# A change to a kernel

A Trainium2 kernel in Tile. Each change is traced through the code before it is run; then its result is given, and at the end why.

## The inputs

From the reference program:

~~~python
kernel_name = 'mk_macaron_d4_jaxref_r8_82cc13'
~~~

The reference program's inputs, by name, type and shape:

~~~text
L0_attn_x: float32 [2, 512, 256]
L0_attn_q_w: float32 [256, 256]
L0_attn_k_w: float32 [256, 256]
L0_attn_v_w: float32 [256, 256]
L0_attn_g_w: float32 [256, 256]
L0_attn_out_w: float32 [256, 256]
L0_attn_fc1_w: float32 [256, 1024]
L0_attn_fc1_b: float32 [1024]
L0_attn_fc2_w: float32 [1024, 256]
L0_attn_fc2_b: float32 [256]
L0_attn_retn_norm_w: float32 [256]
L0_attn_final_norm_w: float32 [256]
L0_ffn_wg_router: float32 [32, 256]
L0_ffn_w_gate: float32 [32, 256, 176]
L0_ffn_w_up: float32 [32, 256, 176]
L0_ffn_w_down: float32 [32, 176, 256]
L0_ffn_ws_gate: float32 [256, 352]
L0_ffn_ws_up: float32 [256, 352]
L0_ffn_ws_down: float32 [352, 256]
L1_attn_Wq: float32 [256, 256]
L1_attn_bq: float32 [256]
L1_attn_Wk: float32 [256, 256]
L1_attn_bk: float32 [256]
L1_attn_Wv: float32 [256, 256]
L1_attn_bv: float32 [256]
L1_attn_Wo: float32 [256, 256]
L1_attn_bo: float32 [256]
L1_attn_Wi: float32 [256, 1]
L1_attn_bi: float32 [1]
L1_ffn_weight: float32 [256, 256]
L1_ffn_bias: float32 [256]
L2_attn_W_in: float32 [256, 1288]
L2_attn_conv_w: float32 [768, 4]
L2_attn_conv_b: float32 [768]
L2_attn_dt_bias: float32 [8]
L2_attn_A_log: float32 [8]
L2_attn_D_param: float32 [8]
L2_attn_norm_w: float32 [512]
L2_attn_W_out: float32 [512, 256]
L2_ffn_wg: float32 [256, 8]
L2_ffn_W: float32 [8, 256, 256]
L2_ffn_b: float32 [8, 256]
L3_attn_in_proj_w: float32 [256, 8512]
L3_attn_conv_w: float32 [4352, 4]
L3_attn_conv_b: float32 [4352]
L3_attn_dt_bias: float32 [64]
L3_attn_A_log: float32 [64]
L3_attn_D_param: float32 [64]
L3_attn_norm_w: float32 [4096]
L3_attn_out_proj_w: float32 [4096, 256]
L3_ffn_gate_w: float32 [8, 256]
L3_ffn_w1: float32 [8, 256, 176]
L3_ffn_w2: float32 [8, 176, 256]
L3_ffn_w3: float32 [8, 256, 176]
L3_ffn_sw1: float32 [256, 176]
L3_ffn_sw2: float32 [176, 256]
L3_ffn_sw3: float32 [256, 176]
~~~

## The kernel

This version passes the check below. Parts that the changes do not touch are left out, as marked.

~~~python
from contextlib import ExitStack, contextmanager, nullcontext
from functools import partial
from itertools import groupby
import numpy as np
import concourse.bass as bass
import concourse.tile as tile
from concourse import mybir
F32 = mybir.dt.float32
AF = mybir.ActivationFunctionType
ALU = mybir.AluOpType
AX = mybir.AxisListType
I32 = mybir.dt.int32
PSUM = bass.MemoryType.PSUM
DRAM = bass.MemoryType.DRAM
P = 128
B, S, D = 2, 512, 256
T = B * S
NC = T // P
# ... lines 19 to 24 left out
def _const_array():
    p = np.arange(P)[:, None]
    f = np.arange(P)[None, :]
    parts = {
        "ident": (p == f),
        "le": np.concatenate([p <= f, np.ones((P, S - P), bool)], 1),
        "gt": (p > f),
        "lt": (p < f),
        "hm": (p // DH == np.arange(8)[None, :]),
        "desc": np.broadcast_to(8 - np.arange(8)[None, :], (P, 8)),
        "jrow": np.broadcast_to(np.arange(S)[None, :], (P, S)),
        "icol": np.arange(NC)[None, :] * P + p,
        "before": np.concatenate([np.ones((P, S - P)), p > f, np.zeros((P, S - P))], 1),
        "weight": np.where(p == P - 1, 1.0 + S - P, 1.0),
        "own": (p // 16 % 2 == np.arange(2)[None, :]),
        "own4": (p // 8 % 4 == np.arange(4)[None, :]),
    }
    at, out = 0, []
    for k, v in parts.items():
        v = np.asarray(v, np.float32)
        _CST[k] = (at, v.shape[1])
        at += v.shape[1]
        out.append(v)
    return np.ascontiguousarray(np.concatenate(out, 1))
def _retention_tables():
    angle = (1.0 / 10000.0 ** np.linspace(0.0, 1.0, DH // 2)).astype(np.float32)
    ang = (np.arange(S, dtype=np.float32)[:, None] * np.repeat(angle, 2)[None, :]).astype(np.float64)
    sin, cos = np.sin(ang), np.cos(ang)
    sign = np.where(np.arange(DH) % 2 == 0, -1.0, 1.0)
    i = np.arange(S, dtype=np.float64)[:, None]
    decay = np.log(1.0 - 2.0 ** (-5.0 - np.arange(NH, dtype=np.float64)))[None, :]
    norm = np.sqrt(np.cumsum(np.exp(i * decay), 0))
    qf = np.exp(i * decay) / norm
    kf = np.exp(-i * decay) * DH**-0.5
    tabs = []
    for base in (cos, sin * sign):
        rows = [(base[:, None, :] * g[:, :, None]).reshape(S, D) for g in (qf, kf)]
        tabs.append(np.concatenate(rows, 1))
    t = np.stack(tabs, 1).reshape(CB, P, 2, 2 * D).transpose(1, 0, 2, 3)
    return np.ascontiguousarray(t.reshape(P, -1), np.float32)
_const_array()
class Carve:
    def __init__(self, *flats):
        self.flats, self.at, self.made = flats, [0] * len(flats), {}
    def tile(self, shape, dtype, name):
        if name not in self.made:
            n = int(np.prod(shape[1:]))
            i = next(i for i, f in enumerate(self.flats) if self.at[i] + n <= f.shape[1])
            t = self.flats[i][: shape[0], self.at[i] : self.at[i] + n]
            self.at[i] += n
            if len(shape) == 3:
                t = t.rearrange("p (a b) -> p a b", b=shape[2])
            self.made[name] = t
        return self.made[name]
class Route:
    def __init__(self, net, sb, xT, xn, pre, names, E, F, K, FS, PER, tiles, cap, r, scores, scale):
# ... lines 81 to 86 stand in the diff
        self.rows = net.dram.tile([r * T, D], F32, name=f"rows{net.calls}")
        self.rv = self.rows.rearrange("(c p n) d -> c p n d", p=P, n=r)
        self.tv = self.table[:, :D].rearrange("(b c p) d -> b p c d", p=P, b=B)
        self.m = sb.tile([P, NC], F32, name="m")
        self.s = sb.tile([P, NC, E], F32, name="lg")
        self.mask = sb.tile([P, NC, E], F32, name="tk_mask")
        self.router, self.shared = a[pre + names[0]], [a[pre + n] for n in names[4:]] + [FS]
        self.turned, self.scored, self.chosen = set(), set(), set()
        self.blocks, self.scales = None, {}
    def load(self):
        self.w = self.sb.tile([self.E, D], F32, name="router")
        self.net.nc.sync.dma_start(self.w, self.router)
    def weights(self, psum):
# ... lines 100 to 109 stand in the diff
        self.net.centre(self.xns[c], c, *self.scales.pop(c))
    def norm(self, c):
        self.measure(c)
        self.centre(c)
    def turn(self, c, psum):
        pt = psum.tile([P, KD, P], F32, tag="mm", name="pt_r")
        for k in range(KD):
            self.net.nc.tensor.transpose(pt[:, k, :], self.xns[c][:, k * P : (k + 1) * P], self.net.ident)
        self.net.nc.scalar.copy(self.xT[:, :, c * P : (c + 1) * P], pt)
    def logit(self, c, psum):
        ps = psum.tile([P, self.E], F32, tag="mm", name="ps_lg")
        for k in range(KD):
            self.net.nc.tensor.matmul(
                ps, self.xT[:, k, c * P : (c + 1) * P], self.rT[:, k, :], start=(k == 0), stop=(k == KD - 1)
            )
        self.net.nc.vector.tensor_copy(self.s[:, c, :], ps)
        self.turned.add(c // CB)
    def score(self, b):
        if b not in self.scored:
            self.scored.add(b)
            bs = slice(b * CB, (b + 1) * CB)
            self.scores(self.s[:, bs], self.m[:, bs])
    def choose(self, b):
        if b not in self.chosen:
            self.chosen.add(b)
            bs = slice(b * CB, (b + 1) * CB)
            self.net.topk(self.sb, self.mask[:, bs], self.s[:, bs], self.E, self.K, b)
    def store(self, b, engine):
        engine.dma_start(self.tv[b], self.xn[b])
class Net:
    def __init__(self, ctx, tc, a, out):
        self.ctx, self.tc, self.nc, self.a, self.out = ctx, tc, tc.nc, a, out
        self.keep = ctx.enter_context(tc.tile_pool(name="keep", bufs=1))
        self.wpool = ctx.enter_context(tc.tile_pool(name="weights", bufs=5))
        self.dram = ctx.enter_context(tc.tile_pool(name="hbm", bufs=1, space=DRAM))
        self.turn, self.calls = 0, 0
        self.route = self.late = None
        self.pending = {}
        self.ahead = None
        nc = self.nc
        self.x = self.keep.tile([P, NC, D], F32, name="x")
        for b in range(B):
            nc.sync.dma_start(
                self.x[:, b * CB : (b + 1) * CB, :], a["L0_attn_x"][b].rearrange("(c p) d -> p c d", p=P)
            )
        n = sum(v[1] for v in _CST.values())
        cst = self.keep.tile([P, n], F32, name="cst")
        at = sum(_CST[k][1] for k in ("ident", "le"))
        nc.scalar.dma_start(cst[:, :at], a["cst"][:, :at])
        nc.scalar.dma_start(cst[:, at:], a["cst"][:, at:])
# ... lines 160 to 206 left out
    def settle(self, b, n=CB, psum=None):
        parts = self.pending.get(b, [])
        while len(parts) > CB - n:
            parts.pop(0)(psum)
        if not parts:
# ... lines 212 to 271 left out
    def layernorm_T(self, es, psum):
        xT, self.turned = self.turned, None
        early = xT is not None
        if self.late:
            xT = self.lateT
        elif not early:
            xT = es.enter_context(self.tc.tile_pool(name="xT", bufs=1)).tile([P, KD, T], F32, name="xT")
        p = es.enter_context(self.tc.tile_pool(name="ln", bufs=1))
        made = {}
        def normed():
            return self.laten if self.late else p.tile([P, CB, D], F32, tag="xn", name="xn")
        def measure(b):
            made[b] = self.scales(p, b)
# ... lines 285 to 288 left out
        def row(b):
            if b == 0 and early:
# ... lines 291 to 294 left out
            measure(b)
# ... lines 296 to 317 left out
        return xT, row, measure, norm, turn
# ... lines 319 to 326 left out
    def topk(self, pool, out, s, e, k, b):
# ... lines 328 to 334 left out
        thr = m8[:, :, k - 1 : k].to_broadcast([P, CB, e])
# ... lines 336 to 341 left out
        nc.vector.tensor_tensor(cum, cum, need.unsqueeze(2).to_broadcast([P, CB, e]), ALU.is_le)
# ... lines 343 to 412 left out
    def comb_transposed(self, pool, psum, comb, groups):
        ct = pool.tile([8, groups, T], F32, name="combT")
# ... lines 415 to 423 left out
    def slots(self, sb, tp, psM, mask, e, cap, r):
# ... lines 425 to 437 left out
        nc.vector.tensor_tensor(row, row, first.unsqueeze(2).to_broadcast([P, NC, e]), ALU.add)
# ... lines 439 to 441 left out
        nc.vector.scalar_tensor_tensor(keep, pos[:, :NC, :], float(cap), mask, ALU.is_lt, ALU.mult)
# ... lines 443 to 452 left out
    def slot_lists(self, sb, tp, bank, hl, row, r, e0, hi, pad, tag=None):
        nc = self.nc
        LO, CT = 32, 32
# ... lines 456 to 502 left out
        parts = [partial(low, j) for j in range(LO)] + [partial(high, j) for j in range(hi)] + [meet]
        return {e0 + i: (get, put, i * nt) for i in range(G)}, parts
    def experts_sparse(self, ew, ps, xes, table, rows, lists, w, ex, f, tiles, beside=(), ahead=4, wp=None, done=None):
# ... lines 506 to 510 left out
        def load(e):
            t = wp.tile([P, 2 * (KD * f + D)], F32, tag="wo", name="wo") if wp else self.w("we")
            wgu = t[:, : 2 * KD * f].rearrange("p (n k f) -> p n k f", k=KD, n=2)
            wd = t[:FH, 2 * KD * f : 2 * KD * f + 2 * D].rearrange("p (q d) -> p q d", q=2)
            nc.sync.dma_start(wgu[:, 0], g[e].rearrange("(p k) f -> p k f", k=KD))
            nc.sync.dma_start(wgu[:, 1], up[e].rearrange("(p k) f -> p k f", k=KD))
            nc.sync.dma_start(wd, down[e].rearrange("(p q) d -> p q d", q=2))
            self.loaded.append(self.last_on("SP"))
            return wgu, wd
        def gather(n, e, js):
            xe = xes[n % len(xes)]
            get, _, at = lists[e]
            for i, j in enumerate(js):
                nc.gpsimd.indirect_dma_start(
# ... lines 525 to 528 left out
                    bounds_check=T - 1,
# ... lines 530 to 566 left out
        def down_(n, e, js, hT, wd):
# ... lines 568 to 573 left out
                        py[:, i, :], hT[:, q, i * P : (i + 1) * P], wd[:, q, :], start=(q == 0), stop=(q == 1)
                    )
            self.evac(y, py)
            _, put, at = lists[e]
            for i, j in enumerate(js):
                put_rows = nc.gpsimd.indirect_dma_start(
                    rows,
                    bass.IndirectOffsetOnAxis(put[:, at + j : at + j + 1], 0),
                    y[:, i, :],
                    None,
                    bounds_check=last,
                    oob_is_err=False,
                )
                for other in self.puts:
                    self.tc.declare_no_dep(put_rows.ins, other.ins, reason="no two slots have one row")
                for other in self.taken:
                    self.tc.declare_no_dep(put_rows.ins, other, reason="lower ranks than this expert can have")
                self.puts.append(put_rows)
            if done and js[-1] == tiles[-1]:
                done(e)
        units = [(e, tiles[i : i + 2]) for e in ex for i in range(0, len(tiles), 2)]
        N = len(units)
        st, held = {}, {}
        def fetch(n):
            e, js = units[n]
            if e not in held:
                held[e] = load(e)
            st[n] = [held[e], gather(n, e, js)]
        for n in range(min(ahead, N)):
            fetch(n)
        for n in range(N + 2):
            if n + ahead < N:
                fetch(n + ahead)
            if n < N and n != 1:
                st[n].append(turn_x(n, st[n][1], len(units[n][1])))
            if 0 <= n - 2 < N:
                st[n - 2].append(turn_h(n - 2, st[n - 2][3], len(units[n - 2][1])))
            if 0 <= n - 1 < N:
                (wgu, _), xe, xeT = st[n - 1][:3]
                e, js = units[n - 1]
                st[n - 1].append(hidden(n - 1, e, xe, xeT, wgu, len(js)))
            if n == 1 and n < N:
                st[n].append(turn_x(n, st[n][1], len(units[n][1])))
            if 0 <= n - 2 < N:
                down_(n - 2, *units[n - 2], st[n - 2][4], st[n - 2][0][1])
                del st[n - 2]
            for _ in range(min(4, len(beside))):
                beside.pop(0)()
    def moe(self, pre, names, E, F, K, FS, PER, tiles, cap, r, scores, scale):
# ... lines 623 to 629 stand in the diff
            xes = [lists.tile([P, 2, RW], F32, name=f"xe{i}") for i in range(6)]
            for t in xes:
                nc.gpsimd.memset(t, 0.0)
            with ExitStack() as fs:
                psA = fs.enter_context(tc.tile_pool(name="f0a", bufs=2, space=PSUM))
                psM = fs.enter_context(tc.tile_pool(name="f0m", bufs=4, space=PSUM))
                psL = fs.enter_context(tc.tile_pool(name="f0l", bufs=2, space=PSUM))
                work = fs.enter_context(tc.tile_pool(name="f0w", bufs=2))
                sb = fs.enter_context(tc.tile_pool(name="f0", bufs=1))
                with tc.tile_pool(name="ln", bufs=1) as lp:
                    new = route is None
                    if new:
                        xT = sb.tile([P, KD, T], F32, name="xT")
                        xn = [lp.tile([P, CB, D], F32, name=f"xn{b}") for b in range(B)]
                        route = Route(self, sb, xT, xn, pre, names, E, F, K, FS, PER, tiles, cap, r, scores, scale)
                        route.load()
                        route.weights(psM)
                    xT, s, m, mask, table, rows = route.xT, route.s, route.m, route.mask, route.table, route.rows
                    tail = {}
                    left = [b for b in range(B) if b not in route.turned]
                    with self.in_order(tail, ("PE", "Activation")):
                        if left:
                            self.warm(psM, 4)
                        for b in left:
                            self.layernorm(lp, route.xn[b], b, *self.scales(lp, b))
                            for k in range(KD):
                                self.transpose_tokens(route.xn[b], xT, psM, b, k)
                            self.logits(s[:, b * CB : (b + 1) * CB], psM, xT, route.rT, E, b)
                        normed = self.last_on("Pool")
                        for b in range(B):
# ... lines 660 to 665 stand in the diff
                    with tc.issue_after(normed):
                        for c in range(NC):
                            nc.gpsimd.dma_start(route.rv[c, :, :K, :], zero.unsqueeze(1).to_broadcast([P, K, D]))
                    normed = self.last_on("Pool")
# ... lines 670 to 676 stand in the diff
                    lists, sb, lambda: psL.tile([P, S], F32, tag="mm", name="ps_sl"), hl, row, r, 0, HI, PAD
                )
                for f in parts:
                    f()
                nc.vector.tensor_tensor(s, s, mask, ALU.mult)
                nc.vector.tensor_reduce(m, s, AX.X, ALU.add)
                nc.vector.tensor_scalar(m, m, 1e-20, None, ALU.add)
                nc.vector.reciprocal(m, m)
                nc.vector.tensor_scalar(m, m, scale, None, ALU.mult)
                nc.vector.tensor_tensor(s, s, m.unsqueeze(2).to_broadcast([P, NC, E]), ALU.mult)
                nc.scalar.dma_start(table[:, D:].rearrange("(c p) e -> p c e", p=P), s)
                blocks = route.blocks or self.load_shared(sg, su, sd, FS)
                with tc.issue_after(tail["PE"]) if left else nullcontext():
                    for half in range(B):
                        self.shared_unit(work, psA, psM, xT, blocks, half, 0.5)
                over = lists.tile([1, 1], I32, name="over")
                nc.vector.tensor_scalar(over, full[0:1, :], float(len(tiles) * P), None, ALU.is_gt)
            ew = es.enter_context(tc.tile_pool(name="f0e", bufs=1))
            with tc.tile_pool(name="f0p", bufs=1, space=PSUM) as psE:
                self.puts, self.loaded, self.taken = [], [], []
                sums = {}
                tv = route.rows.rearrange("(c p n) d -> n p c d", p=P, n=r)
                def take(j):
                    if j == 0:
                        t = sums["of"]
                    else:
                        t = ew.tile([P, NC, D], F32, name="yr")
                    nc.sync.dma_start(t, tv[j])
                    self.taken.append(self.last_on("SP"))
                    for c in range(0, NC if j else 0, 2):
                        ac = sums["of"][:, c : c + 2, :]
                        nc.vector.tensor_tensor(ac, ac, t[:, c : c + 2, :], ALU.add)
                def done(e):
                    j = e - (E - K)
                    if j == 0:
                        sums["of"] = self.w("sums")[:, : NC * D].rearrange("p (c d) -> p c d", d=D)
                    if 0 <= j < early:
                        take(j)
                beside = []
                for e0 in range(G, E, G):
                    more, parts = self.slot_lists(
                        ew, ew, lambda: psE.tile([P, S], F32, tag="ps_ye1", name="ps_sl"), hl, row, r, e0, HI, PAD
                    )
                    where.update(more)
                    beside += parts
                args = (table, rows), ((wg, wu, wd), list(range(E)), F)
                self.experts_sparse(ew, psE, xes, *args[0], where, *args[1], tiles, beside, done=done)
            self.prepare_next([normed] * new + [self.loaded[E // 4]] * (self.calls <= 2))
            with tc.tile_pool(name="f0q", bufs=1, space=PSUM) as psE:
                some = nc.values_load(over[0:1, 0:1], min_val=0, max_val=1)
                wp = es.enter_context(tc.tile_pool(name="f0o", bufs=3))
                with tc.If(some > 0):
                    rest = list(range(len(tiles), -(-cap // P)))
                    where = {}
                    with tc.tile_pool(name="f0r", bufs=1) as rp:
                        for e0 in range(0, E, P // (4 * PER)):
                            more, parts = self.slot_lists(
                                wp,
                                rp,
                                lambda: psE.tile([P, S], F32, tag="ps_ye1", name="ps_sl"),
                                hl, row, r, e0, 4 * PER, 4 * PER, "o",
                            )
                            where.update(more)
                            for f in parts:
                                f()
                    self.taken = []
                    self.experts_sparse(ew, psE, xes, *args[0], where, *args[1], rest, ahead=0, wp=wp)
                    for j in range(early):
                        take(j)
        for c in range(0, NC, 2):
            xc = self.x[:, c : c + 2, :]
            nc.vector.tensor_tensor(xc, xc, sums["of"][:, c : c + 2, :], ALU.add)
        ys = {}
        def add_rows(b, cc, psum):
            n = K - early
            for r in range(B):
                if r not in ys and (r == b or cc == 0):
                    ys[r] = self.w("y2")[:, : CB * n * D].rearrange("p (c n d) -> p c n d", c=CB, n=n)
                    for i in range(CB):
                        nc.sync.dma_start(ys[r][:, i], route.rv[r * CB + i, :, early:K, :])
            y, xc = ys[b][:, cc], self.x[:, b * CB + cc, :]
            if psum and n > 1:
                ps = psum.tile([P, D], F32, tag="mm", name="ps_add")
                for j in range(n):
                    nc.tensor.matmul(ps, self.ident, y[:, j], start=(j == 0), stop=(j == n - 1))
                nc.vector.tensor_tensor(xc, xc, ps, ALU.add)
                return
            for j in range(n):
                nc.vector.tensor_tensor(xc, xc, y[:, j], ALU.add)
        for b in range(B):
            self.pending[b] = [partial(add_rows, b, cc) for cc in range(CB)]
    def l0_routed(self):
        nc = self.nc
        E, K = 32, 6
        def softmax(s, m):
            mb = m.unsqueeze(2).to_broadcast([P, CB, E])
            nc.vector.tensor_reduce(m, s, AX.X, ALU.max)
            nc.vector.tensor_tensor(s, s, mb, ALU.subtract)
            nc.scalar.activation(s, s, AF.Exp)
            nc.vector.tensor_reduce(m, s, AX.X, ALU.add)
# ... lines 777 to 790 stand in the diff
    def l3_ffn(self):
        self.moe(*self.l3_routed())
    @contextmanager
    def l0_weights(self):
        with self.tc.tile_pool(name="l0keep", bufs=1) as sb:
            self.tab = sb.tile([P, CB, 2, 2 * D], F32, name="tab")
            self.small = sb.tile([P, 1024], F32, name="small")
            yield
    def l0_attn_ahead(self):
        a, pre = self.a, "L0_attn_"
        w1 = self.w("w1")[:, : KD * 5 * D].rearrange("p (k n d) -> p k n d", k=KD, n=5)
        for n, name in enumerate(("q_w", "k_w", "v_w", "g_w", "out_w")):
            self.nc.sync.dma_start(w1[:, :, n, :], a[pre + name].rearrange("(k p) d -> p k d", p=P))
        nw, fw = self.col(pre + "retn_norm_w", D), self.col(pre + "final_norm_w", D)
        fb1, fb2 = self.col(pre + "fc1_b", a[pre + "fc1_w"].shape[1]), self.row(pre + "fc2_b")
        self.w1 = w1, nw, fw, fb1, fb2
        self.nc.sync.dma_start(self.tab.rearrange("p c s d -> p (c s d)"), a["tab"])
    def l0_attn(self):
        nc, tc, a = self.nc, self.tc, self.a
        pre = "L0_attn_"
        HQ = 32
        NQ = P // HQ
        NG = NH // NQ
        assert NQ == NG
        with ExitStack() as es:
            sb = es.enter_context(tc.tile_pool(name="a0", bufs=1))
            wk = es.enter_context(tc.tile_pool(name="a0w", bufs=2))
            psS = es.enter_context(tc.tile_pool(name="a0s", bufs=1, space=PSUM))
            psM = es.enter_context(tc.tile_pool(name="a0m", bufs=2, space=PSUM))
            w1, nw, fw, fb1, fb2 = self.w1
            tab = self.tab
            F = a[pre + "fc1_w"].shape[1]
            NF = F // P
            half = sb.tile([P, NH], F32, name="half")
            nc.gpsimd.memset(half, -0.5)
            h0 = sb.tile([P, NC, D], F32, name="h0")
            sc = sb.tile([P, NC, 2], F32, name="ln_sc")
            nb = sb.tile([P, NC], F32, name="ln_nb")
            mvs = {}
            def settle(c):
                if c < NC:
                    self.settle(c // CB, c % CB + 1)
            def scales(c):
                if c >= NC:
                    return
                mv = mvs[c] = self.moment(sb, c, c)
                var = mv[:, 1:2]
                nc.gpsimd.tensor_scalar(sc[:, c, 0:1], var, 1.0 + EPS, EPS * EPS, ALU.mult, ALU.add)
                nc.gpsimd.tensor_scalar(sc[:, c, 1:2], var, EPS, None, ALU.add)
                nc.gpsimd.tensor_tensor(sc[:, c, :], sc[:, c, :], half[:, :2], ALU.pow)
# ... lines 841 to 942 left out
            def scores(c):
# ... lines 944 to 951 left out
                for r in range(NQ):
                    sT = wk.tile([P, NG, P], F32, tag=f"sT{r}", name=f"sT{r}", bufs=1)
                    nc.vector.tensor_tensor(
                        sT, ps[r], self.c["le"][:, :P].unsqueeze(1).to_broadcast([P, NG, P]), ALU.mult
# ... lines 956 to 983 left out
            def gate(c):
# ... lines 985 to 1007 left out
                nc.gpsimd.tensor_tensor(od, od, ss.unsqueeze(2).to_broadcast([P, NH, DH]), ALU.mult)
# ... lines 1009 to 1060 left out
                    py = psS.tile([P, D], F32, tag=f"s{cc % 4}", name="py")
# ... lines 1062 to 1074 left out
            with self.in_order({}):
# ... lines 1076 to 1114 left out
                xT = flat[:, : KD * T].rearrange("p (k t) -> p k t", k=KD)
                xn = flat[:, KD * T : KD * T + CB * D].rearrange("p (c d) -> p c d", c=CB)
                at = KD * T + CB * D
                route = self.route = Route(self, Carve(flat[:, at:], self.small), xT, [xn, xn], *self.l0_routed())
                route.load()
                route.blocks = self.load_shared(*route.shared)
                route.clear()
# ... lines 1122 to 1180 left out
    def l1(self):
# ... lines 1182 to 1190 left out
        with ExitStack() as es:
# ... lines 1192 to 1199 left out
            xT = sbe.tile([P, KD, T], F32, name="xT")
            qT = sb.tile([P, KD, T], F32, name="qT")
# ... lines 1202 to 1230 left out
            def measure(c):
                ms[c] = self.scale(sb, f"a_{c}", c)
# ... lines 1233 to 1239 left out
            def importance(b):
# ... lines 1241 to 1249 left out
                nc.vector.tensor_tensor(
                    own,
                    ibs[b].rearrange("p (c t) -> p c t", c=CB),
                    self.ident.unsqueeze(1).to_broadcast([P, CB, P]),
# ... lines 1254 to 1345 left out
            with tc.tile_pool(name="a1m", bufs=4, space=PSUM) as psM:
                self.warm(psM, 18)
                for c in range(NC + 4):
# ... lines 1349 to 1360 left out
                    if 0 <= c - 3 < NC:
                        measure(c - 3)
                    if c >= 4:
                        norm(c - 4)
                    if c == 1:
                        nc.gpsimd.tensor_copy(wib, wi.to_broadcast([P, KD, P]))
# ... lines 1367 to 1375 left out
                for b in range(B):
                    nc.gpsimd.memset(vas[b], 0.0)
                    nc.gpsimd.tensor_copy(
                        vas[b][:, :, DH : DH + 1], self.c["weight"].unsqueeze(1).to_broadcast([P, NH, 1])
# ... lines 1380 to 1391 left out
            def scores(n):
# ... lines 1393 to 1402 left out
                nc.vector.tensor_tensor(p, half, mh.unsqueeze(3).to_broadcast([P, NQ, 2, P]), ALU.subtract)
# ... lines 1404 to 1429 left out
            def finish(c):
# ... lines 1431 to 1439 left out
                nc.vector.tensor_tensor(
                    o, p3[:, :, 0:DH], den.unsqueeze(2).to_broadcast([P, NH, DH]), ALU.mult
# ... lines 1442 to 1481 left out
                if n >= 5 and n % 2:
                    if (n - 5) // 2 < NC:
                        front((n - 5) // 2)
                    if 0 <= (n - 7) // 2 < NC:
                        turn_x((n - 7) // 2)
                if n >= 8 and n % 2 == 0 and (n - 8) // 2 < NC:
                    back((n - 8) // 2)
    @contextmanager
    def l2_weights(self):
        nc, tc, a = self.nc, self.tc, self.a
        E = 8
        pre = "L2_ffn_"
        with tc.tile_pool(name="f2keep", bufs=1) as keep:
            self.w8T = keep.tile([P, KD, E, D], F32, name="w8T")
            self.b8 = keep.tile([E, D], F32, name="b8")
            self.wg8 = keep.tile([P, KD, E], F32, name="wg8")
            self.into = keep.tile([P, KD, T], F32, name="nxT")
            nc.sync.dma_start(self.wg8, a[pre + "wg"].rearrange("(k p) e -> p k e", p=P))
            nc.sync.dma_start(self.b8, a[pre + "b"])
            with tc.tile_pool(name="f2pm", bufs=4, space=PSUM) as psM:
                for e0 in range(0, E, 4):
                    wn = self.w("w8")[:, : 4 * KD * D].rearrange("p (e c d) -> p e c d", e=4, c=KD)
                    for e in range(4):
                        nc.sync.dma_start(wn[:, e], a[pre + "W"][e0 + e].rearrange("(c p) d -> p c d", p=P))
                    for k in range(KD):
                        for e2 in range(0, 4, 2):
                            ps = psM.tile([P, 2, KD, P], F32, tag="mm", name="ps_w8")
                            for e in range(2):
                                for c in range(KD):
                                    nc.tensor.transpose(
                                        ps[:, e, c, :], wn[:, e2 + e, c, k * P : (k + 1) * P], self.ident
                                    )
                            self.evac(
                                self.w8T[:, k, e0 + e2 : e0 + e2 + 2, :].rearrange("p e d -> p (e d)"),
                                ps.rearrange("p e c d -> p (e c d)"),
                            )
            yield
    def l2_ffn(self):
        nc, tc = self.nc, self.tc
        E = 8
        with ExitStack() as es:
            sb = es.enter_context(tc.tile_pool(name="f2", bufs=3))
            st = es.enter_context(tc.tile_pool(name="f2s", bufs=1))
            psM = es.enter_context(tc.tile_pool(name="f2m", bufs=8, space=PSUM))
            ms, xts, ws, wTs, nms = {}, {}, {}, {}, {}
            into, self.into = self.into, None
            self.turned = into
            route = None
            if into is None:
# ... lines 1531 to 1539 stand in the diff
            def next_turn(c):
                if c not in nms:
                    return
                xn = self.centre(sb.tile([P, D], F32, tag="nxn", name="nxn"), c, *nms.pop(c))
                pt = psM.tile([P, KD, P], F32, tag="mm", name="pt_nx")
                for k in range(KD):
                    nc.tensor.transpose(pt[:, k, :], xn[:, k * P : (k + 1) * P], self.ident)
                nc.scalar.copy(into[:, :, c * P : (c + 1) * P], pt)
            def measure(c):
                ms[c] = self.scale(st, c, c)
            def turn(c):
                if c == NC:
                    return
                xn = self.centre(sb.tile([P, D], F32, tag="xn", name="xn"), c, *ms.pop(c))
                pt = psM.tile([P, KD, P], F32, tag="mm", name="pt")
                for k in range(KD):
                    nc.tensor.transpose(pt[:, k, :], xn[:, k * P : (k + 1) * P], self.ident)
                xts[c] = sb.tile([P, KD, P], F32, tag="xT", name="xT")
                nc.scalar.copy(xts[c], pt)
            def gates(c):
                if c == NC:
                    return
                pl = psM.tile([P, E], F32, tag="mm", name="pl")
                for k in range(KD):
                    nc.tensor.matmul(pl, xts[c][:, k, :], self.wg8[:, k, :], start=(k == 0), stop=(k == KD - 1))
                m, t, r = (st.tile([P, 1], F32, name=f"{n}{c}") for n in ("m", "t", "r"))
                lg = sb.tile([P, E], F32, tag="lg", name="lg")
                oh = sb.tile([P, E], F32, tag="oh", name="oh")
                w = ws[c] = st.tile([P, E], F32, name=f"w{c}")
                nc.vector.tensor_reduce(m, pl, AX.X, ALU.max)
                nc.vector.tensor_scalar(lg, pl, m, None, ALU.subtract)
                nc.scalar.activation(w, lg, AF.Exp)
                nc.vector.scalar_tensor_tensor(oh, lg, 0.0, self.c["desc"], ALU.is_equal, ALU.mult)
                nc.vector.tensor_reduce(t, oh, AX.X, ALU.max)
                nc.vector.tensor_scalar(oh, oh, t, 0.5, ALU.is_equal, ALU.mult)
                nc.vector.tensor_reduce(r, w, AX.X, ALU.add)
                nc.vector.reciprocal(r, r)
                nc.vector.scalar_tensor_tensor(w, w, r, oh, ALU.mult, ALU.mult)
            def experts(c, e2):
                if c < 0:
                    return
                xT, w, xc = xts[c], ws[c], self.x[:, c, :]
                ps = psM.tile([P, 2, D], F32, tag="mm", name="ps_y")
                for k in range(KD):
                    nc.tensor.matmul(
                        ps, xT[:, k, :], self.w8T[:, k, 2 * e2 : 2 * e2 + 2, :], start=(k == 0), stop=(k == KD - 1)
                    )
                for e in range(2):
                    ei = 2 * e2 + e
                    nc.vector.scalar_tensor_tensor(xc, ps[:, e, :], w[:, ei : ei + 1], xc, ALU.mult, ALU.add)
            def bias_turn(c):
                if c < 0:
                    return
                ct = psM.tile([E, P], F32, tag="mm", name="ps_ct")
                nc.tensor.transpose(ct, ws[c], self.ident)
                wTs[c] = sb.tile([E, P], F32, tag="wT", name="wT")
# ... lines 1596 to 1615 left out
            for c in range(-1, NC):
# ... lines 1617 to 1620 left out
                if n == 0:
                    measure(0)
                    measure(1)
                if n + 1 < NC and n:
                    measure(n + 1)
# ... lines 1626 to 1643 left out
    def mixer_constants(self, pre, nh, sb):
# ... lines 1645 to 1660 left out
        def turn(psum):
            nc.vector.tensor_copy(
                v[:NX, 2, :].rearrange("m (two d) -> m two d", two=2), d.unsqueeze(2).to_broadcast([NX, 2, P // 2])
# ... lines 1664 to 1676 left out
    def mamba(self, pre, win, wout, nh):
# ... lines 1678 to 1687 left out
        with ExitStack() as es:
            psM = es.enter_context(tc.tile_pool(name=pre + "m", bufs=3, space=PSUM))
            xT, row, measure, norm, turn = self.layernorm_T(es, psM)
# ... lines 1691 to 1709 left out
            def decay_sums(b):
# ... lines 1711 to 1722 left out
                nc.vector.tensor_tensor(t1, pd, prm[:, 0, :].unsqueeze(1).to_broadcast(sh), ALU.add)
# ... lines 1724 to 1735 left out
                nc.vector.scalar_tensor_tensor(
                    da, d, -1.0, nA.unsqueeze(1).to_broadcast(sh), ALU.mult, ALU.mult
# ... lines 1738 to 1784 left out
            CT = sb.tile([P, T], F32, name="CT")
# ... lines 1786 to 1792 left out
            def products(b):
# ... lines 1794 to 1804 left out
                nc.vector.tensor_tensor(
                    m, pm, self.c["le"][:, :P].unsqueeze(1).to_broadcast([P, CB, P]), ALU.mult
                )
                nc.scalar.copy(M, m)
            def bp(t):
                return t.unsqueeze(2).to_broadcast([P, HG, HP])
# ... lines 1811 to 1874 left out
            def masked(k):
                nc.vector.tensor_tensor(
                    k["lm"], k["lm"], M[:, k["cc"], :].unsqueeze(1).to_broadcast([P, HG, P]), ALU.mult
                )
            def from_start(k):
                if k["cc"] > 0:
                    ct = CT[:, k["c"] * P : (k["c"] + 1) * P].unsqueeze(1).to_broadcast([P, HG, P])
# ... lines 1882 to 1904 left out
                py = k["py"] = psA.tile([P, NM, P], F32, name="py")
# ... lines 1906 to 1991 left out
            def both(parts):
                for p in parts:
# ... lines 1994 to 1996 left out
            with self.in_order(tail, ("PE", "Activation", "DVE")):
# ... lines 1998 to 2010 left out
                if few:
                    measure(1)
                b_taps()
                next(d0)
                next(d0)
                if few:
                    norm(1)
                c_taps()
                next(d0)
                x[0][0]()
                if few:
                    turn(1, 0)
                    turn(1, 1)
                else:
                    self.settle(1)
                x.append(prep_front(us[0], 1))
                next(d0)
                next(d0)
                next(d0, None)
                x[1][0]()
                for i in range(3):
                    chunk(i)
                b_silu()
                c_silu()
                products(0)
                x[0][1]()
                x[1][1]()
                x.append(prep_front(us[0], 2))
                prep_back(us[0], 0)
                x[2][0]()
                x[2][1]()
                prep_back(us[0], 1)
                x.append(prep_front(us[0], 3))
                exponents(ks[0])
                x[3][0]()
                x[3][1]()
                prep_back(us[0], 2)
                exponents(ks[1])
                if few:
                    next(d1)
                raised(ks[0])
                if few:
                    next(d1)
                    next(d1)
                back = (us[0], NM - 1)
                if few:
                    later = {0: [d1.__next__, d1.__next__, d1.__next__], 1: [d1.__next__, lambda: next(d1, None)]}
                else:
                    parts = [lambda: measure(1), None, lambda: norm(1), lambda: turn(1, 0), lambda: turn(1, 1)]
                    parts += [d1.__next__] * 7 + [lambda: next(d1, None)]
                    later = {i: [f] for i, f in enumerate(parts) if f}
# ... lines 2062 to 2068 stand in the diff
                parts += [lambda: (route.store(0, nc.sync), route.turn(2, psM), route.turn(3, psM), route.logit(0, psM))]
                parts += [lambda: (route.logit(1, psM), route.logit(2, psM)), lambda: route.logit(3, psM)]
                later.update({first + i: [f] for i, f in enumerate(parts)})
            convs = ((0, 0), (0, 1)) if few else ((NG - 4, CB - 1), (NG - 3, CB - 1))
            for s in range(NS):
                n, cc = steps[s]
                nxt = n + 1 < len(order)
                last = order[n] == (0, NG - 1)
                k, ahead = ks[s], s + 2 < NS
                with self.in_order(tail):
                    if s > 0:
                        squares(ks[s - 1])
                    if cc == 0 and n + 2 < len(order):
                        fetch_wx(*order[n + 2])
                    if cc == 2 and n + 2 < len(order):
                        fetch_wt(*order[n + 2])
                    chunk(s + 3)
                    if cc % 2 and ahead:
                        exponents(ks[s + 2])
                    elif cc % 2 == 0:
                        masked(k)
                    rest = None
                    if nxt:
                        taps, rest = prep_front(unit(n + 1), cc)
                        taps()
                    if back:
                        prep_back(*back)
                        back = None
                    z_gate(k)
                    to_end(k)
                    if rest:
                        rest()
                        back = (us[n + 1], cc)
                    if cc % 2 and ahead:
                        raised(ks[s + 1])
                    elif cc % 2 == 0:
                        masked(ks[s + 1])
                    if s + 1 < NS:
                        from_start(ks[s + 1])
                    main(k)
                    gate(k)
                    both(later.get(s, ()))
                    if cc % 2 == 0 and ahead:
                        exponents(ks[s + 2])
                    if s > 0:
                        all_squares(ks[s - 1])
                        project(ks.pop(s - 1))
                if s > 0 and n and cc == 0 and order[n][1] == 0:
                    add_row(order[n - 1][0])
                with self.in_order(tail):
# ... lines 2119 to 2146 left out
def macaron_kernel(tc, a, out, stages=STAGES):
    with ExitStack() as ctx:
# ... lines 2149 to 2153 left out
        for layer, parts in groupby(stages, lambda s: s[:2]):
            with getattr(net, layer + "_weights", nullcontext)():
                for s in parts:
# ... lines 2157 to 2178 left out
~~~

## The check

Each version is built for the chip and then run in the instruction-level simulator with its race detector on. The run must end, and the outputs must be finite and agree with the reference within bounds. A version can fail by a data race, a semaphore race, a deadlock, NaN or inf, wrong values, a read of memory that it has not written, or a refusal by the build. The simulator fills memory that was never written with NaN and refuses most reads of bytes that still belong to an earlier tile. Tile gives a tile its slot at its first write; tiles of one tag take their slots in the order in which the code first writes them, while other ready work may be reordered; a deadlock over slots is found when the kernel is built.

## Change 1, to the kernel above

~~~diff
--- before.py
+++ after.py
@@ -81,6 +81,7 @@
         self.net, self.sb, self.xT, self.xn = net, sb, xT, xn
         self.xns = [xn[c // CB][:, c % CB, :] for c in range(NC)]
         self.E, self.K, self.cap, self.r, self.scores = E, K, cap, r, scores
+        self.early = K - max(1, K // 3)
         a = net.a
         net.calls += 1
         self.table = net.dram.tile([T, D + E], F32, name=f"table{net.calls}")
@@ -100,10 +101,11 @@
         self.rT = self.net.router_weights(self.sb, psum, self.w, self.E)
     def clear(self):
         nc = self.net.nc
+        n = self.K if self.cap < T else self.early
         zero = self.sb.tile([P, D], F32, name="zero")
         nc.gpsimd.memset(zero, 0.0)
         for c in range(NC):
-            nc.sync.dma_start(self.rv[c, :, : self.K, :], zero.unsqueeze(1).to_broadcast([P, self.K, D]))
+            nc.sync.dma_start(self.rv[c, :, :n, :], zero.unsqueeze(1).to_broadcast([P, n, D]))
     def measure(self, c):
         self.scales[c] = self.net.scale(self.sb, f"r{c}", c)
     def centre(self, c):
@@ -623,7 +625,6 @@
         nc, tc, a = self.nc, self.tc, self.a
         _, wg, wu, wd, sg, su, sd = (a[pre + n] for n in names)
         RW = D + E
-        early = K - max(1, K // 3)
         route, self.route = self.route, None
         with ExitStack() as es:
             lists = es.enter_context(tc.tile_pool(name="f0li", bufs=1))
@@ -660,6 +661,7 @@
                             route.score(b)
                         for b in left:
                             route.store(b, nc.scalar)
+                early = route.early
                 if cap < T and new:
                     zero = lists.tile([P, D], F32, name="zero")
                     nc.vector.memset(zero, 0.0)
@@ -670,7 +672,7 @@
                 for b in range(B):
                     route.choose(b)
                 hl, row, full = self.slots(lists, sb, psL, mask, E, cap, r)
-                HI = len(tiles) * 4
+                HI = (len(tiles) + 1) * 4
                 PAD = 1 << (HI - 1).bit_length()
                 G = P // PAD
                 where, parts = self.slot_lists(
@@ -777,14 +779,14 @@
             nc.vector.reciprocal(m, m)
             nc.vector.tensor_tensor(s, s, mb, ALU.mult)
         names = ("wg_router", "w_gate", "w_up", "w_down", "ws_gate", "ws_up", "ws_down")
-        return "L0_ffn_", names, E, 176, K, 352, 4, [0, 1], 2 * (T * K // E), 8, softmax, 0.5
+        return "L0_ffn_", names, E, 176, K, 352, 4, [0], 2 * (T * K // E), 8, softmax, 0.5
     def l0_ffn(self):
         self.moe(*self.l0_routed())
     def l3_routed(self):
         def sigmoid(s, m):
             self.nc.scalar.activation(s, s, AF.Sigmoid)
         names = ("gate_w", "w1", "w3", "w2", "sw1", "sw3", "sw2")
-        return "L3_ffn_", names, 8, 176, 2, 176, 8, [0, 1, 2], T, 2, sigmoid, 0.5 * 2.5
+        return "L3_ffn_", names, 8, 176, 2, 176, 8, [0, 1], T, 2, sigmoid, 0.5 * 2.5
     def next_route(self):
         route = self.route = Route(self, Carve(self.latec), self.lateT, [self.laten] * 2, *self.l3_routed())
         return route
@@ -1531,9 +1533,10 @@
                 self.late = self.ctx.enter_context(tc.tile_pool(name="late", bufs=1, side="right"))
                 self.lateT = self.late.tile([P, KD, T], F32, name="lateT")
                 self.laten = self.late.tile([P, CB, D], F32, name="laten")
-                self.latec = self.late.tile([P, 720], F32, name="latec")
+                self.latec = self.late.tile([P, 944], F32, name="latec")
                 route = self.next_route()
                 route.load()
+                route.clear()
             def next_measure(c):
                 if into is not None and 0 <= c < CB:
                     nms[c] = self.scale(st, f"n{c}", c)
@@ -2062,7 +2065,7 @@
             if not few:
                 route = self.next_route()
                 first = NS - 7
-                parts = [lambda: (route.load(), route.measure(0), route.measure(1))]
+                parts = [lambda: (route.load(), route.clear(), route.measure(0), route.measure(1))]
                 parts += [lambda: (route.measure(2), route.measure(3), route.centre(0))]
                 parts += [lambda: (route.weights(psM), route.centre(1), route.centre(2))]
                 parts += [lambda: (route.centre(3), route.turn(0, psM), route.turn(1, psM))]
~~~

### Trace

1. Hunks in order.
 - `Route.__init__` gains `self.early`.
 - `clear` writes `n` ranks of `rows` instead of `K`.
 - `moe` drops its own `early` and later reads `route.early`.
 - `HI` becomes `(len(tiles) + 1) * 4`.
 - L0 `tiles` goes from `[0, 1]` to `[0]`, and L3 from `[0, 1, 2]` to `[0, 1]`.
 - `latec` grows from 720 to 944 columns.
 - `route.clear()` is added in `l2_ffn`, and in the first of the late parts of `mamba`. Both add a Pool memset of a carved `zero` and eight SP DMAs into `rows`.

2. Names first. `self.early = K - max(1, K // 3)` gives 6 - 2 = 4 for L0 and 2 - 1 = 1 for L3, as the removed line did. In `moe`, `early = route.early` stands after `route = Route(...)` has replaced a None. Its readers are `done`, `for j in range(early)` and `add_rows`, all later. In `clear`, `self.cap` and `self.early` are set in the constructor before any call. The names are bound.

3. `HI`. L0: (1+1)*4 = 8, formerly 2*4 = 8. L3: (2+1)*4 = 12, formerly 12. `PAD` stays 8 and 16, and `G` stays 16 and 8. The lists therefore keep their shapes; the main pass reads only columns `at + j` with j = 0 for L0 and j = 0, 1 for L3. `at` is `i * nt`, with `nt` on a line left out, but the printed arguments `HI` and `PAD` of the call keep their values. No column moves.

4. Which slots are still served? `over` now compares `full` with 128 for L0 and 256 for L3. The mean load is 1024*6/32 = 192 for L0 and 1024*2/8 = 256 for L3, so some expert exceeds the limit in practically any draw, and `tc.If(some > 0)` is entered. L0 `cap` is 384, so `rest` = `range(1, 3)` = [1, 2]. L3 `cap` is 1024, so `rest` = `range(2, 8)`. Main and rest together cover slots 0..383 and 0..1023 without gap or overlap. The lists inside the If span 4*PER*32 = 512 and 1024 slots. Coverage is complete.

5. Does the main pass read rows that only the If writes? `done(e)` calls `take(j)` for j < early, and `nc.sync.dma_start(t, tv[j])` reads rank j of all tokens before the If. In L3, `take(0)` comes at e = 6 and reads rank 0, while tokens past slot 255 have no row there yet. Without a clear those bytes would never have been written. `clear` in L3 has cap = T, so n = 1 and it writes `self.rv[c, :, :1, :]` for c = 0..7: 8*128 rows of rank 0, exactly `tv[0]`. L0 has 384 < 1024, so n = 6 and all six ranks that L0 uses are cleared as before. The read finds zeros or results.

6. Rank 1 of L3 is not cleared. It is read by `add_rows` through `route.rv[..., early:K, :]`, called from `self.pending` after the If. By then every slot has been put, in the main pass or the rest; if `over` is 0, no slot lay past 255. Those bytes are written.

7. Is every L3 route cleared? `l2_ffn` makes one when `into is None` and calls `clear`; `mamba` makes the other when `not few` and its first part calls `clear`. A route made inside `moe` clears only under `cap < T and new`, which is false for L3. The stage list is left out, but the two `next_route` sites match an ffn, mixer, ffn order with the second `l2_ffn` seeing `self.into` None. Nothing printed sends L3 through the `new` path.

8. The second summation. Inside the If, `self.taken = []` is set before the rest's puts, so no put there is declared free of the main pass's takes; the write after read on `rows` is tracked. Then `for j in range(early): take(j)` runs: j = 0 reloads `sums["of"]` whole, and j = 1..3 (L0) add `yr`. The partial sums are discarded, so nothing is counted twice.

9. Do the no-dependency declarations still hold? In the main pass, puts are freed from earlier takes. L3: after `take(0)` at e = 6 only e = 7 puts; a token's lower-ranked expert out of two is at most 6, so e = 7 writes rank 1. L0: `take(j)` follows e = 26 + j, and rank j cannot belong to a higher expert. Puts of the rest against main puts carry "no two slots have one row", which holds over disjoint slots. No unordered overlap appears.

10. Unit schedules. L0 has one unit per expert before and after, now with one tile; one-tile units already existed as L3's `[2]`. L3 goes from 16 units to 8, each loading a new expert with `ahead=4`. Load n+4 at trip n meets five `weights` buffers. At n = 1, load 5 needs an earlier slot, freed by `down_(0)` at trip 2, whose work needs weights 0 and gathers already issued. At n = 3 the last load, 7, is issued, and `sums` follows at trip 8. On SP the earlier loads precede the waiting one, so no queue loop forms. L0 had the same depth over 32 experts, with the same six `xes`: n+4 reuses the tile of n-2, whose `hidden` was written at trip n-1. `self.loaded[E // 4]` is entry 2 of 8 loads. This closes.

11. Units in the If. L0: [1, 2], one per expert. `fetch(n)` loads expert n while n-1 and n-2 live, three against `bufs=3`. L3: [2,3], [4,5], [6,7], three units on one held load, as [3,4], [5,6], [7] were. Two tiles per unit fit `xe`, made with 2 rows of tiles. In L3 no new tag appears.

12. `clear` operands. `zero` is carved as [128, 256]; Pool memsets SBUF, which is legal, and the SP DMA goes SBUF to DRAM with `to_broadcast([P, 1, D])`, a legal source. The Trainium skill's DMA page says that a DMA depending on another's bytes must wait on completion; the puts' overlap with the clear on `rows` is tracked, as nothing declares it away. In `mamba` the memset enters Pool in written order, and for data the SP DMAs wait only for it.

13. Does `zero` fit the carve? Known columns: m 8, lg 64, mask 64, router 256, zero 256, total 648; a transposed router of KD*E = 16 would make 664. That leaves 280 for the `scale` tiles and `topk`, whose bodies are left out. The old 720 left 312 for the same. The fit depends on the old carve having at least 32 spare columns; the deciding lines are not printed. SBUF grows by 224*4 = 896 bytes per partition, and the total cannot be formed.

14. Weighing. No certain fault follows from the printed lines. The riskiest new access is the main pass's `take(0)` in L3, reading rank 0 before the If has written it; `self.rv[c, :, :n, :]` with n = 1, reached from both `next_route` sites, closes it. What remains is the unseen carve total, which would be a build refusal, and the If path now carrying the result. The forecast is a pass.

Verdict before the run: it passes the check (chance of passing: 77 in 100).

### Result

The version passed the check.

## Why change 1 passed

A near version produced NaN or inf:

~~~text
NonfiniteError: rows3_11621 has 33024 nan elements, 12.59765625%
~~~

From that version to this one:

~~~diff
--- before.py
+++ after.py
@@ -82,4 +82,5 @@
         self.xns = [xn[c // CB][:, c % CB, :] for c in range(NC)]
         self.E, self.K, self.cap, self.r, self.scores = E, K, cap, r, scores
+        self.early = K - max(1, K // 3)
         a = net.a
         net.calls += 1
@@ -101,8 +102,9 @@
     def clear(self):
         nc = self.net.nc
+        n = self.K if self.cap < T else self.early
         zero = self.sb.tile([P, D], F32, name="zero")
         nc.gpsimd.memset(zero, 0.0)
         for c in range(NC):
-            nc.sync.dma_start(self.rv[c, :, : self.K, :], zero.unsqueeze(1).to_broadcast([P, self.K, D]))
+            nc.sync.dma_start(self.rv[c, :, :n, :], zero.unsqueeze(1).to_broadcast([P, n, D]))
     def measure(self, c):
         self.scales[c] = self.net.scale(self.sb, f"r{c}", c)
@@ -624,5 +626,4 @@
         _, wg, wu, wd, sg, su, sd = (a[pre + n] for n in names)
         RW = D + E
-        early = K - max(1, K // 3)
         route, self.route = self.route, None
         with ExitStack() as es:
@@ -661,4 +662,5 @@
                         for b in left:
                             route.store(b, nc.scalar)
+                early = route.early
                 if cap < T and new:
                     zero = lists.tile([P, D], F32, name="zero")
@@ -1532,7 +1534,8 @@
                 self.lateT = self.late.tile([P, KD, T], F32, name="lateT")
                 self.laten = self.late.tile([P, CB, D], F32, name="laten")
-                self.latec = self.late.tile([P, 720], F32, name="latec")
+                self.latec = self.late.tile([P, 944], F32, name="latec")
                 route = self.next_route()
                 route.load()
+                route.clear()
             def next_measure(c):
                 if into is not None and 0 <= c < CB:
@@ -2063,5 +2066,5 @@
                 route = self.next_route()
                 first = NS - 7
-                parts = [lambda: (route.load(), route.measure(0), route.measure(1))]
+                parts = [lambda: (route.load(), route.clear(), route.measure(0), route.measure(1))]
                 parts += [lambda: (route.measure(2), route.measure(3), route.centre(0))]
                 parts += [lambda: (route.weights(psM), route.centre(1), route.centre(2))]
~~~

The easiest place to break was `take(0)` in the main L3 pass. `done(e)` calls it at e = 6, before `tc.If(some > 0)` runs. It loads all of rank 0 with `nc.sync.dma_start(t, tv[j])`. With main tiles `[0, 1]` only 256 slots per expert are stored by then, so later tokens have no rank-0 row yet.

The near version cleared nothing for L3: neither `next_route` site called `clear`, and `if cap < T and new` is false when cap is T. Its message counts 33024 NaN elements at 12.59765625%. That makes 262144 elements, which is 1024 × 256, the size of one `tv[0]` load; 33024 is 129 rows of 256. The message names only `rows3_11621`; of the printed reads of `rows`, only `take` loads that many elements, and only an L3 buffer was left uncleared, so the reader is the L3 `take(0)`.

This version adds `route.clear()` at both sites. `n = self.K if self.cap < T else self.early` gives 1 for L3, exactly rank 0. The early read finds stored rows or zeros, and inside the If `take(j)` reloads `sums["of"]` after the remaining puts. Rank 1 is read only by `add_rows`, afterwards.

The rule, that never-written memory is NaN, comes from the check's text. The same early read stands in the kernel before the change, where `[0, 1, 2]` served 384 slots first; that this sufficed for the drawn inputs is likely.

On a chip. No chip run of this version is shown, and a pass in the simulator leaves that open.

The trace in hindsight. The forecast was right. Step 5 decided it: it asked whether `take(0)` reads rows that only the If writes, and closed this with the one-rank clear. Step 6 covered rank 1 and step 8 the second summation. The carve recount holds: 648 + 16 = 664, leaving 280 of 944 against 312 of 720 before.

Step 13 rested on left-out `scale` and `topk` bodies; the pass settles that the carve fits. Step 7 guessed at the unprinted stage list; the pass supports it. Step 3 left `nt` unseen, and step 4 took the meaning of `full` from its use; correct values support both.

To carry over. When a change moves stores from a main pass into a later conditional pass, check every whole-buffer read between them, and check that each path creating the buffer clears at least the ranks read early.
